# A change to a kernel

A Trainium2 kernel in raw Bass. Each change is traced through the code before it is run; then its result is given, and at the end why.

## The inputs

From the reference program:

~~~python
kernel_name = 'mk_seq_preln_d4_jaxref_r8_d91d40'
~~~

The reference program's inputs, by name, type and shape:

~~~text
L0_attn_x: float32 [4, 512, 128]
L0_attn_w_qkv: float32 [384, 128]
L0_attn_w_o: float32 [128, 128]
L0_ffn_q_node_w: float32 [15, 128]
L0_ffn_q_node_b: float32 [15]
L0_ffn_q_w1: float32 [16, 128, 64]
L0_ffn_q_b1: float32 [16, 64]
L0_ffn_q_w2: float32 [16, 64, 128]
L0_ffn_q_b2: float32 [16, 128]
L0_ffn_k_node_w: float32 [15, 128]
L0_ffn_k_node_b: float32 [15]
L0_ffn_k_w1: float32 [16, 128, 64]
L0_ffn_k_b1: float32 [16, 64]
L0_ffn_k_w2: float32 [16, 64, 128]
L0_ffn_k_b2: float32 [16, 128]
L0_ffn_v_node_w: float32 [15, 128]
L0_ffn_v_node_b: float32 [15]
L0_ffn_v_w1: float32 [16, 128, 64]
L0_ffn_v_b1: float32 [16, 64]
L0_ffn_v_w2: float32 [16, 64, 128]
L0_ffn_v_b2: float32 [16, 128]
L1_attn_Wq: float32 [128, 128]
L1_attn_Wk: float32 [128, 128]
L1_attn_Wv: float32 [128, 128]
L1_attn_Wout: float32 [128, 128]
L1_attn_bout: float32 [128]
L1_ffn_router_w: float32 [128, 16]
L1_ffn_router_b: float32 [16]
L1_ffn_w_gate: float32 [16, 128, 176]
L1_ffn_w_up: float32 [16, 128, 176]
L1_ffn_w_down: float32 [16, 176, 128]
L1_ffn_sw_gate: float32 [128, 176]
L1_ffn_sw_up: float32 [128, 176]
L1_ffn_sw_down: float32 [176, 128]
L2_attn_in_proj_w: float32 [256, 128]
L2_attn_conv_w: float32 [128, 1, 4]
L2_attn_conv_b: float32 [128]
L2_attn_x_proj_w: float32 [33, 128]
L2_attn_dt_proj_w: float32 [128, 1]
L2_attn_dt_proj_b: float32 [128]
L2_attn_A_log: float32 [128, 16]
L2_attn_out_proj_w: float32 [128, 128]
L2_ffn_Wg: float32 [128, 8]
L2_ffn_W1: float32 [8, 128, 256]
L2_ffn_W2: float32 [8, 128, 256]
L2_ffn_W3: float32 [8, 256, 128]
L3_attn_W_in: float32 [128, 128]
L3_attn_b_in: float32 [128]
L3_attn_W_gx: float32 [128, 128]
L3_attn_b_gx: float32 [128]
L3_attn_W_ga: float32 [128, 128]
L3_attn_b_ga: float32 [128]
L3_attn_a_param: float32 [128]
L3_attn_W_out: float32 [128, 128]
L3_attn_b_out: float32 [128]
L3_ffn_weight: float32 [8, 128, 128]
L3_ffn_bias: float32 [8, 128]
L3_ffn_router_weight: float32 [8, 128]
L3_ffn_router_bias: float32 [8]
~~~

## The kernel

This version passes the check below. Parts that the changes do not touch are left out, as marked.

~~~python
from contextlib import ExitStack
import numpy as np
import concourse.bass as bass
from concourse import mybir
F32 = mybir.dt.float32
BF16 = mybir.dt.bfloat16
U32 = mybir.dt.uint32
ALU = mybir.AluOpType
ACT = mybir.ActivationFunctionType
AX = mybir.AxisListType
P = 128
D = 128
NB, S = 4, 512
TT = S // P
NTOK = NB * S
EPS = 1e-5
DEPTH, LEAF_W = 4, 64
LEAVES, NODES = 2 ** DEPTH, 2 ** DEPTH - 1
HCH = LEAVES * LEAF_W // P
OFF_PATH = 2.0 ** 60
SCALE0 = float(np.float32(1.0) / np.sqrt(D).astype(np.float32))
HEADS, DH = 16, 8
SCALE1 = float(DH ** (-0.25))
GROUPS = HEADS // 4
PARTS = 3
MROW = PARTS * PARTS * DH
KSTACK = 96
E1, F1, K1 = 16, 176, 2
F1R = F1 - P
CAP = int(np.ceil(1.25 * NTOK * K1 / E1))
NSTATE, DCONV = 16, 4
E2, H2 = 8, 256
E3 = 8
TREES = ("q", "k", "v")
def shape_constants():
    import ml_dtypes
    bf = ml_dtypes.bfloat16
    eye = np.eye(P, dtype=np.float32)
    center = (eye - np.float32(1.0 / D)).astype(np.float32)
    mean = np.full((P, P), 1.0 / D, np.float32)
    ones = np.ones((P, P), np.float32)
    path = np.zeros((P, 3, LEAVES), np.float32)
    for leaf in range(LEAVES):
        node = 0
        for step in range(DEPTH):
            bit = leaf >> (DEPTH - 1 - step) & 1
            for f in range(3):
                path[32 * f + node, f, leaf] = 1.0 if bit else -1.0
                if not bit:
                    path[32 * f + NODES, f, leaf] += 1.0
            node = 2 * node + 1 + bit
        path[[32 * f + NODES for f in range(3)], range(3), leaf] -= DEPTH
    leafpath = np.zeros((P, P), np.float32)
    for f in range(3):
        leafpath[:, 32 * f:32 * f + LEAVES] = path[:, f]
    offpath = np.zeros((P, 3, HCH, P), np.float32)
    for c in range(HCH):
        for row in range(P):
            offpath[:, :, c, row] = path[:, :, 2 * c + row // LEAF_W] * OFF_PATH
    pick = np.zeros((KSTACK, 32, P), np.float32)
    for n in range(32):
        pick[[n, 32 + n, 64 + n], n] = 1.0
    rowsum = np.zeros((P, P), np.float32)
    for j in range(4):
        rowsum[32 * j + DH, 32 * j:32 * j + 32] = 1.0
    before = np.triu(np.ones((P, P), np.float32), 1)
    iota = np.broadcast_to(np.arange(16, dtype=np.float32), (P, 16)).copy()
    return {
        "c_eye": eye, "c_center": center, "c_mean": mean, "c_ones": ones, "c_leafpath": leafpath.astype(bf),
        "c_offpath": offpath.astype(bf), "c_pick": pick.astype(bf), "c_rowsum": rowsum,
        "c_before": before, "c_iota": iota,
    }
def build(nc, a, out, upto=99):
    with ExitStack() as ctx:
        held = {}
        ctx.enter_context(nc.allow_non_contiguous_dma(reason="a bias goes one element to a partition"))
        def sb(name, shape, dt=F32):
            return ctx.enter_context(nc.sbuf_tensor("sb_" + name, shape, dt))
        def sem(name):
            if name not in held:
                held[name] = ctx.enter_context(nc.semaphore(name))
            return held[name]
        psum = ctx.enter_context(nc.psum_tensor("psum", [P, 8, S], F32))
        x = sb("x", [P, NB, S])
        h = sb("h", [P, NB, S])
        eye, center, mean, ones = (sb(n, [P, P]) for n in ("eye", "center", "mean", "ones"))
        rowsum, before, iota = sb("rowsum", [P, P]), sb("before", [P, P]), sb("iota", [P, 16])
# ... lines 88 to 90 left out
        eps = sb("eps", [P, 1])
        one = sb("one", [P, 1])
        WV0, WO0, WQ1, WK1, WV1, WO1, WX2, WZ2, WOUT2, WSSM, WROUT3, WNODE = range(12)
        wT = sb("wT", [P, 12, D])
        nodeT = wT[:, WNODE, :]
        WIDE = sb("wide", [P, 6 * LEAVES * LEAF_W])
# ... lines 97 to 120 left out
        W_IN, W_GX, W_GA, W_OUT = range(4)
        w_3 = sb("w_3", [P, 4, D])
        b_3 = sb("b_3", [P, 4])
# ... lines 124 to 129 left out
        top_at = sb("top_at", [P, TT, 8], U32)
        top_f = sb("top_f", [P, TT, 8])
        chosen = sb("chosen", [P, TT, 16])
        weight = sb("weight", [P, TT, 16])
        earlier = sb("earlier", [P, TT + 1, 16])
        small = sb("small", [P, 8, TT])
        wparts = sb("wparts", [KSTACK, S], BF16)
        SCR = 12800
        scr = sb("scr", [P, SCR])
        def view(at, n, dt=F32):
            return scr[:, at:at + n] if dt is F32 else scr[:, at:at + n].bitcast(dt)
        squares = view(0, NB * S).rearrange("p (b s) -> p b s", b=NB)
        std = view(NB * S, NB * S).rearrange("p (b s) -> p b s", b=NB)
        wraw = view(4096, 12 * D).rearrange("p (n d) -> p n d", n=12)
        rows = view(8192, NB * TT * D).rearrange("p (t d) -> p t d", d=D)
        part_r, lt = view(10244, S)[0:32], view(10756, S)
        part_b = view(11268, S // 2, BF16)[0:32]
        hidden = view(0, HCH * S).rearrange("p (c s) -> p c s", c=HCH)
        qT0, kT0, v0 = view(4096, S), view(4608, S), view(5120, S)
        probs0 = view(5632, 2 * S).rearrange("p (r s) -> p r s", r=2)
        probsT0 = view(6656, TT * S).rearrange("p (k s) -> p k s", k=TT)
        gates = view(8704, S // 2, BF16)
        leaf = view(8960, S)
        token_sum, value_sum, attn0 = view(0, NB), view(4, NB), view(8, NB)
        expT = view(0, 8192).rearrange("p (r j k s) -> p r j k s", r=2, j=4, k=2)
        qrem, krem = view(8192, S), view(8704, S)
        qparts = view(9216, 768, BF16).rearrange("p (i s) -> p i s", i=PARTS)
        kparts = view(9984, 768, BF16).rearrange("p (i s) -> p i s", i=PARTS)
        vT1 = view(10752, S)
        mrem = view(10752, S)
# ... lines 160 to 181 left out
        xw, gx, ga, dec, drv, st3 = (view(n * S, S) for n in range(6))
        sel3 = view(0, S)
        picked = view(512, 2 * S).rearrange("p (r s) -> p r s", r=2)
        q_bounce = nc.dram_tensor("q_bounce", [PARTS, P, S], BF16, kind="Internal").ap()
        k_bounce = nc.dram_tensor("k_bounce", [PARTS, P, S], BF16, kind="Internal").ap()
        x_ready, ln_done = sem("x_ready"), sem("ln_done")
        ATTN0, FFN0, ATTN1, FFN1, ATTN2, FFN2, ATTN3, FFN3 = range(8)
        def x_before(stage):
            return NB * (stage + 1)
        def turn(k, b):
            return b + NB * (k - 1)
        block = ctx.enter_context(nc.Block())
        @block.sync
        def _(sp):
            sp.dma_start(eye[:], a["c_eye"]).then_inc(sem("eye_loaded"), 16)
            xr = a["L0_attn_x"].rearrange("b (t p) d -> p (b t) d", p=P)
            sp.dma_start(rows, xr).then_inc(sem("rows_loaded"), 16)
            for t, n in ((center, "c_center"), (mean, "c_mean"), (ones, "c_ones")):
                sp.dma_start(t[:], a[n]).then_inc(sem("ln_consts"), 16)
            sp.wait_ge(sem("cleared"), 3)
            square = {WV0: a["L0_attn_w_qkv"][2 * D:3 * D, :], WO0: a["L0_attn_w_o"], WQ1: a["L1_attn_Wq"], WK1: a["L1_attn_Wk"],
                      WV1: a["L1_attn_Wv"], WO1: a["L1_attn_Wout"], WX2: a["L2_attn_in_proj_w"][0:D, :],
                      WZ2: a["L2_attn_in_proj_w"][D:2 * D, :], WOUT2: a["L2_attn_out_proj_w"], WSSM: a["L2_attn_x_proj_w"],
                      WROUT3: a["L3_ffn_router_weight"]}
            for n, src in square.items():
                sp.dma_start(wraw[0:src.shape[0], n, :], src).then_inc(sem("wraw_loaded"), 16)
            for f, name in enumerate(TREES):
                sp.dma_start(wraw[32 * f:32 * f + NODES, WNODE, :], a[f"L0_ffn_{name}_node_w"]).then_inc(sem("wraw_loaded"), 16)
            def column(name):
                return a[name].rearrange("(n o) -> n o", o=1)
            groups = {}
            def load(group, dst, src):
                groups[group] = groups.get(group, 0) + 16
                sp.dma_start(dst, src).then_inc(sem(group), 16)
            load("trees_loaded", leafpath[:], a["c_leafpath"])
            load("trees_loaded", offpath[:], a["c_offpath"])
            for f, name in enumerate(TREES):
                load("trees_loaded", node_b[32 * f:32 * f + NODES, :], column(f"L0_ffn_{name}_node_b"))
                load("trees_loaded", b2[32 * f:32 * f + LEAVES, f, :], a[f"L0_ffn_{name}_b2"])
# ... lines 221 to 223 left out
            load("attn1_loaded", rowsum[:], a["c_rowsum"])
            sp.wait_ge(sem("cleared"), N_CLEARED)
            load("attn1_loaded", bout1[:], column("L1_attn_bout"))
            load("ffn1_loaded", before[:], a["c_before"])
# ... lines 228 to 258 left out
            sp.wait_ge(sem("wT_ready"), 3)
# ... lines 260 to 263 left out
            if upto >= ATTN1:
                with sp.Fori(0, NB) as b:
# ... lines 266 to 270 left out
                    for i in range(PARTS):
                        for j in range(PARTS):
                            r = DH * (PARTS * i + j)
                            sp.dma_start(qstack[r:r + DH, :, :], q_bounce[i].rearrange("(h d) s -> d h s", d=DH)).then_inc(sem("stacked"), 16)
                            sp.dma_start(kstack[r:r + DH, :, :], k_bounce[j].rearrange("(h d) s -> d h s", d=DH)).then_inc(sem("stacked"), 16)
                    sp.wait_ge(sem("mparts_ready"), b + 1)
                    for i in range(PARTS):
                        sp.dma_start(qstack[96 + i:97 + i, :, :], mparts[0:HEADS, i, :]).then_inc(sem("max_stacked"), 16)
            if upto >= FFN0:
                sp.wait_ge(x_ready, x_before(ATTN1))
            if upto >= FFN0:
                load("ffn2_loaded", w1_2, a["L2_ffn_W1"].rearrange("e d n -> d e n"))
                load("ffn2_loaded", w2_2, a["L2_ffn_W2"].rearrange("e d n -> d e n"))
                load("ffn2_loaded", w3_2, a["L2_ffn_W3"].rearrange("e (k p) n -> p e k n", p=P))
                load("ffn2_loaded", wg2[:], a["L2_ffn_Wg"])
            orr = out.rearrange("(t p) d -> p t d", p=P)
            for b in range(NB):
                sp.wait_ge(sem("out_rows"), b + 1)
                sp.dma_start(orr[:, b * TT:(b + 1) * TT, :], rows[:, b * TT:(b + 1) * TT, :]).then_inc(sem("stored"), 16)
            sp.wait_ge(sem("stored"), 16 * NB)
            if upto < 7:
                for g, n in groups.items():
                    sp.wait_ge(sem(g), n)
        @block.gpsimd
        def _(pool):
            clears = [(wraw, 0.0), (b2[:], 0.0), (node_b[:], 0.0), (eps[:], EPS), (one[:], 1.0), (woT[:], 0.0),
                      (rest[:], 0.0), (down1[:], 0.0), (v32[:], 0.0), (qstack[64:P, :, :], 0.0), (kstack[64:96, :, :], 0.0),
                      (kstack[96:P, :, :], 1.0), (wparts[:], 0.0), (earlier[:, 0, :], 0.0), (bias3[:], 0.0), (router1_b[:], 0.0),
                      (router3_b[:], 0.0)]
            assert len(clears) == N_CLEARED - 1
            for n, (t, value) in enumerate(clears):
                if n >= 1:
                    pool.wait_ge(sem("cleared"), n)
                pool.memset(t, value).then_inc(sem("cleared"), 1)
            pool.wait_ge(sem("cleared"), N_CLEARED - 1)
            pool.memset(v32[:, :, :, DH], 1.0).then_inc(sem("cleared"), 1)
            if upto < ATTN2:
                return
            with pool.Fori(0, NB) as b:
                for n in range(NSTATE):
                    r = n % 2
                    pool.wait_ge(sem("b_spread"), b * NSTATE + n + 1)
                    if n == 0:
                        pool.wait_ge(sem("dtx_ready"), b + 1)
                    if n >= 2:
                        pool.wait_ge(sem("scanned"), b * NSTATE + n - 1)
                    nc.gpsimd.tensor_tensor(drive[:, r, :], dtx, bcast_b[:, r, :], ALU.mult).then_inc(sem("drive_ready"), 1)
        @block.tensor
        def _(pe):
            def bank(n, m=S):
                return psum[:, n, 0:m]
            def mm(out_, w, r, start=True, stop=True, **kw):
                return nc.tensor.matmul(out_, w, r, start=start, stop=stop, **kw)
            def layer_norm(s):
                for half in range(2):
                    pe.wait_ge(x_ready, x_before(s))
                    if s == 0 and half == 0:
                        pe.wait_ge(sem("ln_consts"), 48)
                        pe.wait_ge(sem("wT_ready"), 3)
                    for k in range(2):
                        m = mm(bank(4 * half + k), center[:], x[:, 2 * half + k, :])
                    m.then_inc(sem("ln_centered"), 1)
                for half in range(2):
                    pe.wait_ge(sem("ln_squared"), 2 * s + half + 1)
                    for k in range(2):
                        m = mm(bank(4 * half + 2 + k), mean[:], squares[:, 2 * half + k, :])
                    m.then_inc(sem("ln_var"), 1)
            def stage_norm(s):
                layer_norm(s)
                pe.wait_ge(ln_done, 2 * s + 2)
            pe.wait_ge(sem("eye_loaded"), 16)
            pe.wait_ge(sem("rows_loaded"), 16)
            for b in range(NB):
                for t in range(TT):
                    m = nc.tensor.transpose(psum[:, b, t * P:(t + 1) * P], rows[:, b * TT + t, :], eye[:])
                m.then_inc(sem("x_turned"), 1)
            pe.wait_ge(sem("wraw_loaded"), 16 * (11 + 3))
            for k in range(3):
                for t in range(4):
                    m = nc.tensor.transpose(psum[:, 4 + k, t * P:(t + 1) * P], wraw[:, 4 * k + t, :], eye[:])
                m.then_inc(sem("w_turned"), 1)
            stage_norm(ATTN0)
            pe.wait_ge(sem("wT_ready"), 3)
            pe.wait_ge(sem("token_sums"), 1)
            mm(psum[:, 0, 0:NB], wT[:, WV0, :], token_sum).then_inc(sem("attn0_mm"), 1)
            pe.wait_ge(sem("attn0_out"), 1)
            mm(psum[:, 1, 0:NB], wT[:, WO0, :], value_sum).then_inc(sem("attn0_mm"), 1)
            if upto >= FFN0:
                stage_norm(FFN0)
                pe.wait_ge(sem("trees_loaded"), 16 * (2 + 15))
                n_hid = 3 * HCH
                with pe.Fori(0, NB) as b:
                    pe.wait_ge(x_ready, b + x_before(FFN0))
                    mm(bank(6), nodeT, h[:, b, :]).then_inc(sem("scored0"), 1)
                    pe.wait_ge(sem("gates_ready"), b + 1)
                    mm(bank(7), leafpath[:], gates).then_inc(sem("counted0"), 1)
                    def out_of(i):
                        f, c = divmod(i, HCH)
                        pe.wait_ge(sem("hid_act" if i % 2 == 0 else "hid_dve"), b * (n_hid // 2) + i // 2 + 1)
                        if f < 2:
                            m = mm(bank(3 + f), w2[f][:, c, :], hidden[:, c, :], c == 0, False)
# ... lines 372 to 385 left out
                        m.then_inc(sem("tree_out"), 1)
# ... lines 387 to 401 left out
                        def attend(t):
                            pe.wait_ge(sem("probs0"), b * TT + t + 1)
                            if t >= 2:
                                pe.wait_ge(sem("probsT0"), b * TT + t - 1)
                            for k in range(TT):
                                m = nc.tensor.transpose(psum[:, (2, 6)[t % 2], k * P:(k + 1) * P], probs0[:, t % 2, k * P:(k + 1) * P], eye[:])
                            m.then_inc(sem("probs_turned0"), 1)
# ... lines 409 to 441 left out
                    def score_pairs(u):
                        g, p = divmod(u, 2)
                        for j in range(4):
                            n = 4 * u + j
                            if n >= 2:
                                pe.wait_ge(sem("exp1"), b * 32 + n - 1)
                            for k in range(2):
                                kt = 2 * p + k
                                m = mm(bank(2 * (n % 2) + k), kstack[:, 4 * g + j, kt * P:(kt + 1) * P], qstack[:, 4 * g + j, :])
                            m.then_inc(sem("scoresT1"), 1)
                    def values(u):
                        g, p = divmod(u, 2)
                        pe.wait_ge(sem("exp1"), b * 32 + 4 * u + 4)
                        if p == 0 and g >= 2:
                            pe.wait_ge(sem("head_raw_ready"), b * GROUPS + g - 1)
                        for k in range(2):
                            kt = 2 * p + k
                            for j in range(4):
                                m = mm(psum[32 * j:32 * j + 32, 4 + g % 2, :], v32[:, kt, 4 * g + j, :], expT[:, u % 2, j, k, :],
                                       kt == 0, kt == TT - 1, tile_position=(0, 32 * j))
                        m.then_inc(sem("keys_added"), 1)
                    def spread(g):
                        pe.wait_ge(sem("head_raw_ready"), b * GROUPS + g + 1)
                        if g >= 1:
                            pe.wait_ge(sem("head_inv_ready"), b * GROUPS + g)
                        mm(bank(6), rowsum[:], head_raw).then_inc(sem("sum_spread"), 1)
                    def project(g):
                        pe.wait_ge(sem("head_out_ready"), b * GROUPS + g + 1)
                        mm(bank(7), woT[:, g, :], head_out, g == 0, g == GROUPS - 1).then_inc(sem("attn_out1"), 1)
# ... lines 471 to 482 left out
            def turn_logits(k, b, n):
                pe.wait_ge(sem("route_logits"), turn(k, b) + 1)
                for t in range(TT):
                    m = nc.tensor.transpose(psum[:, 1, t * P:(t + 1) * P], lt[:, t * P:(t + 1) * P], eye[:])
                m.then_inc(sem("route_logits_turned"), 1)
            def turn_weights(k, b, n):
                pe.wait_ge(sem("route_weights"), turn(k, b) + 1)
                for t in range(TT):
                    m = nc.tensor.transpose(psum[0:n, 3, t * P:(t + 1) * P], weight[:, t, 0:n], eye[:])
                m.then_inc(sem("route_weights_turned"), 1)
# ... lines 493 to 506 left out
                    def down(e):
                        pe.wait_ge(sem("hid1_ready"), b * NE1 + e + 1)
                        mm(bank(7), down0[:, e, :], hid0[:, e % 2, :], e == 0, False).then_inc(sem("down0_done"), 1)
                        if e % 2 == 1 or e == NE1 - 1:
                            m = mm(bank(7), down1[:, e // 2, :], hid1[:, (e // 2) % 2, :], False, False)
                        if e == NE1 - 1:
                            mm(bank(7), eye[:], h[:, b, :], False, True).then_inc(sem("ffn1_out"), 1)
# ... lines 514 to 541 left out
                    def add_state(n):
                        pe.wait_ge(sem("read_ready"), b * NSTATE + n + 1)
                        mm(bank(6), eye[:], read[:, n % 2, :], n == 0, n == NSTATE - 1).then_inc(sem("y_added"), 1)
# ... lines 545 to 556 left out
            if upto >= FFN2:
                stage_norm(FFN2)
                pe.wait_ge(sem("ffn2_loaded"), 64)
                with pe.Fori(0, NB) as b:
# ... lines 561 to 565 left out
                    NC = 2 * E2
                    def down2(i):
                        e, k = divmod(i, 2)
                        pe.wait_ge(sem("hid2_ready"), b * NC + i + 1)
                        m = mm(bank(7), w3_2[:, e, k, :], hid0[:, i % 2, :], i == 0, i == NC - 1)
                        m.then_inc(sem("down2_done"), 1)
# ... lines 572 to 586 left out
            if upto >= ATTN3:
                stage_norm(ATTN3)
                pe.wait_ge(sem("attn3_loaded"), 16 * 9)
                with pe.Fori(0, NB) as b:
                    pe.wait_ge(x_ready, b + x_before(ATTN3))
                    mm(bank(0), w_3[:, W_IN, :], h[:, b, :]).then_inc(sem("xw_done"), 1)
                    pe.wait_ge(sem("xw_ready"), b + 1)
                    mm(bank(1), w_3[:, W_GX, :], xw)
                    mm(bank(2), w_3[:, W_GA, :], xw).then_inc(sem("gates3_done"), 1)
                    pe.wait_ge(sem("state3_ready"), b + 1)
                    mm(bank(3), w_3[:, W_OUT, :], st3).then_inc(sem("attn_out3"), 1)
            if upto >= FFN3:
                stage_norm(FFN3)
                pe.wait_ge(sem("ffn3_loaded"), 48)
                with pe.Fori(0, NB) as b:
                    pe.wait_ge(x_ready, b + x_before(FFN3))
                    mm(psum[0:E3, 0, :], wT[:, WROUT3, 0:E3], h[:, b, :]).then_inc(sem("route_scored"), 1)
                    turn_logits(3, b, E3)
                    turn_weights(3, b, E3)
# ... lines 606 to 615 left out
                    pe.wait_ge(sem("picked_ready"), b * E3 + E3)
                    mm(bank(7), w_e3[:, E3 - 1, :], picked[:, (E3 - 1) % 2, :], False, True).then_inc(sem("y3_added"), 1)
            pe.wait_ge(x_ready, x_before(min(upto, 7) + 1))
            for b in range(NB):
                for t in range(TT):
# ... lines 621 to 623 left out
        def _(act):
            def bank(n, m=S):
                return psum[:, n, 0:m]
            def f(out_, in_, func, **kw):
                return nc.scalar.activation(out_, in_, func, **kw)
            def layer_norm(s):
                for half in range(2):
                    act.wait_ge(sem("ln_centered"), 2 * s + half + 1)
                    f(squares[:, 2 * half:2 * half + 2, :], psum[:, 4 * half:4 * half + 2, :], ACT.Square).then_inc(sem("ln_squared"), 1)
                for half in range(2):
                    act.wait_ge(sem("ln_var"), 2 * s + half + 1)
                    f(std[:, 2 * half:2 * half + 2, :], psum[:, 4 * half + 2:4 * half + 4, :], ACT.Sqrt, bias=eps[:]).then_inc(sem("ln_std"), 1)
            act.wait_ge(sem("cleared"), 5)
            for k in range(3):
                act.wait_ge(sem("w_turned"), k + 1)
                f(wT[:, 4 * k:4 * k + 4, :], bank(4 + k).rearrange("p (n d) -> p n d", n=4), ACT.Copy).then_inc(sem("wT_ready"), 1)
            layer_norm(ATTN0)
            act.wait_ge(sem("attn0_mm"), 1)
            f(value_sum, psum[:, 0, 0:NB], ACT.Copy).then_inc(sem("attn0_out"), 1)
            act.wait_ge(sem("attn0_mm"), 2)
            f(attn0, psum[:, 1, 0:NB], ACT.Copy).then_inc(sem("attn0_out"), 1)
            if upto >= FFN0:
                layer_norm(FFN0)
                act.wait_ge(sem("trees_loaded"), 16 * (2 + 15))
                n_hid = 3 * HCH
                with act.Fori(0, NB) as b:
                    for i in range(0, n_hid, 2):
                        t, c = divmod(i, HCH)
                        act.wait_ge(sem("hidden0"), b * n_hid + i + 1)
                        if i >= HCH:
                            act.wait_ge(sem("tree_out"), b * 3 + t) if c == 0 else None
                        f(hidden[:, c, :], bank(i % 3), ACT.Relu, bias=b1[:, t, c:c + 1]).then_inc(sem("hid_act"), 1)
                        if i in (HCH + 2, 2 * HCH + 2):
                            act.wait_ge(sem("tree_out"), b * 3 + t)
                            f((qT0, kT0)[t - 1], bank(2 + t), ACT.Copy).then_inc(sem("qkv0_ready"), 1)
                    act.wait_ge(sem("tree_out"), b * 3 + 3)
                    f(v0, bank(5), ACT.Copy).then_inc(sem("qkv0_ready"), 1)
                    def copy_turned(t):
                        act.wait_ge(sem("probs_turned0"), b * TT + t + 1)
                        f(probsT0[:, :, t * P:(t + 1) * P], bank((2, 6)[t % 2]).rearrange("p (k q) -> p k q", k=TT),
                          ACT.Copy).then_inc(sem("probsT0"), 1)
                    for t in range(TT):
                        act.wait_ge(sem("shift0"), b * TT + t + 1)
# ... lines 667 to 731 left out
            if upto >= FFN2:
                layer_norm(FFN2)
                act.wait_ge(sem("logits_cleared"), 2)
                NC = 2 * E2
# ... lines 736 to 771 left out
            for b in range(NB):
                act.wait_ge(sem("out_turned"), b + 1)
                f(rows[:, b * TT:(b + 1) * TT, :], bank(b).rearrange("p (t d) -> p t d", t=TT), ACT.Copy).then_inc(sem("out_rows"), 1)
        @block.vector
        def _(dve):
            v = nc.vector
            def bank(n, m=S):
                return psum[:, n, 0:m]
            class Steps:
                def __init__(self, name, b=0, per=0):
                    self.sem, self.b, self.per, self.n = sem(name), b, per, 0
                def did(self, instruction):
                    instruction.then_inc(self.sem, 1)
                    self.n += 1
                def wait(self):
                    dve.wait_ge(self.sem, self.b * self.per + self.n)
                def then(self, instruction_of):
                    self.wait()
                    self.did(instruction_of())
                def end(self):
                    assert self.n == self.per, self.n
            def layer_norm(s):
                for half in range(2):
                    hv = slice(2 * half, 2 * half + 2)
                    dve.wait_ge(sem("ln_std"), 2 * s + half + 1)
                    v.reciprocal(std[:, hv, :], std[:, hv, :]).then_inc(sem("ln_rstd"), 1)
                    dve.wait_ge(sem("ln_rstd"), 2 * s + half + 1)
                    v.tensor_tensor(h[:, hv, :], psum[:, 4 * half:4 * half + 2, :], std[:, hv, :], ALU.mult).then_inc(ln_done, 1)
            def add_to_x(b, n):
                v.tensor_tensor(x[:, b, :], bank(n), x[:, b, :], ALU.add).then_inc(x_ready, 1)
            for b in range(NB):
                dve.wait_ge(sem("x_turned"), b + 1)
                v.tensor_copy(x[:, b, :], bank(b)).then_inc(x_ready, 1)
            layer_norm(ATTN0)
            dve.wait_ge(ln_done, 2)
            v.reduce_sum(token_sum, h[:], AX.X).then_inc(sem("token_sums"), 1)
            dve.wait_ge(sem("attn0_out"), 2)
            for b in range(NB):
                v.tensor_scalar(x[:, b, :], x[:, b, :], attn0[:, b:b + 1], None, ALU.add).then_inc(x_ready, 1)
            if upto >= FFN0:
                layer_norm(FFN0)
                dve.wait_ge(sem("trees_loaded"), 16 * (2 + 15))
                n_hid = 3 * HCH
                with dve.Fori(0, NB) as b:
                    dve.wait_ge(sem("scored0"), b + 1)
                    v.tensor_scalar(gates, bank(6), node_b[:], 0.0, ALU.add, ALU.is_ge).then_inc(sem("gates_ready"), 1)
                    dve.wait_ge(sem("counted0"), b + 1)
                    v.tensor_scalar(leaf, bank(7), 0.0, None, ALU.is_equal).then_inc(sem("leaf_ready"), 1)
                    for i in range(1, n_hid, 2):
                        t, c = divmod(i, HCH)
                        dve.wait_ge(sem("hidden0"), b * n_hid + i + 1)
                        if t >= 1 and c == 1:
                            dve.wait_ge(sem("tree_out"), b * 3 + t)
                        v.tensor_scalar(hidden[:, c, :], bank(i % 3), b1[:, t, c:c + 1], 0.0, ALU.add, ALU.max).then_inc(sem("hid_dve"), 1)
                    for t in range(TT):
                        dve.wait_ge(sem("scores0"), b * TT + t + 1)
# ... lines 828 to 836 left out
            def cut(b, tag, n, scale, rows_, parts, rem, ready):
                src = psum[rows_, n, :]
                st = Steps(tag + "_cut", b, 3)
                st.did(v.tensor_scalar(parts[rows_, 0, :], src, scale, None, ALU.mult))
                st.then(lambda: v.scalar_tensor_tensor(rem[rows_], src, scale, parts[rows_, 0, :], ALU.mult, ALU.subtract))
                st.then(lambda: v.tensor_copy(parts[rows_, 1, :], rem[rows_]))
                st.wait()
                st.end()
                v.tensor_tensor(parts[rows_, 2, :], rem[rows_], parts[rows_, 1, :], ALU.subtract).then_inc(sem(ready), 1)
            if upto >= ATTN1:
# ... lines 847 to 849 left out
                with dve.Fori(0, NB) as b:
# ... lines 851 to 874 left out
                    dve.wait_ge(sem("attn_out1"), b * GROUPS + GROUPS)
                    v.scalar_tensor_tensor(x[:, b, :], bank(7), bout1[:], x[:, b, :], ALU.add, ALU.add).then_inc(x_ready, 1)
            def weight_parts(k, b, src, n):
                st = Steps("route_cut", turn(k, b), 4)
                st.did(v.tensor_copy(wparts[0:n, :], src))
                st.then(lambda: v.tensor_tensor(part_r[0:n, :], src, wparts[0:n, :], ALU.subtract))
                st.then(lambda: v.tensor_copy(part_b[0:n, :], part_r[0:n, :]))
                st.then(lambda: v.tensor_copy(wparts[32:32 + n, :], part_b[0:n, :]))
                st.end()
                v.tensor_tensor(wparts[64:64 + n, :], part_r[0:n, :], part_b[0:n, :], ALU.subtract).then_inc(sem("route_parts"), 1)
            def two_best(st, n, of):
                st.did(v.memset(top_f[:, :, 0:4], 0.0))
                for t in range(TT):
                    st.did(v.max(top[:, t, :], of(t)))
                st.wait()
                st.did(v.memset(top_f[:, :, 4:8], 0.0))
                for t in range(TT):
                    st.did(v.max_index(top_at[:, t, :], top[:, t, :], of(t)))
                st.then(lambda: v.tensor_copy(top_f[:, :, 0:2], top_at[:, :, 0:2]))
                st.wait()
            def clear_logits(stage, k):
                dve.wait_ge(ln_done, 2 * stage + 2)
                v.memset(lt, 0.0).then_inc(sem("logits_cleared"), 1)
            def best(n, t, k):
                return iota[:, 0:n], top_f[:, t, k:k + 1]
            if upto >= FFN1:
                layer_norm(FFN1)
                dve.wait_ge(sem("ffn1_loaded"), 16 * N_FFN1)
                dve.wait_ge(ln_done, 2 * FFN1 + 2)
                v.memset(hid1, 0.0).then_inc(sem("hid1_cleared"), 1)
                dve.wait_ge(sem("hid1_cleared"), 1)
                clear_logits(FFN1, 1)
                with dve.Fori(0, NB) as b:
                    dve.wait_ge(sem("route_logits_turned"), turn(1, b) + 1)
                    l3 = bank(1).rearrange("p (t e) -> p t e", t=TT)[:, :, 0:E1]
                    st = Steps("r1_step", b, 43)
                    st.did(v.reduce_max(small[:, 0, :], l3, AX.X))
                    st.wait()
                    v.tensor_scalar(small[:, 1, :], small[:, 0, :], -1.0, None, ALU.mult).then_inc(sem("r1_shift"), 1)
                    dve.wait_ge(sem("r1_exp"), b + 1)
                    st.did(v.reciprocal(small[:, 3, :], small[:, 2, :]))
# ... lines 916 to 972 left out
            if upto >= ATTN2:
                layer_norm(ATTN2)
                dve.wait_ge(sem("wT_ready"), 3)
                v.tensor_scalar(dt_rep[:], ones[:], wT[:, WSSM, 2 * NSTATE:2 * NSTATE + 1], None, ALU.mult).then_inc(sem("dt_rep_ready"), 1)
                dve.wait_ge(sem("a_exp"), 1)
                v.tensor_scalar(a_neg[:], a_neg[:], -1.0, None, ALU.mult).then_inc(sem("a_neg_ready"), 1)
                dve.wait_ge(ln_done, 2 * ATTN2 + 2)
                v.memset(xpad[:, 0:DCONV - 1], 0.0).then_inc(sem("xpad_cleared"), 1)
                dve.wait_ge(sem("xpad_cleared"), 1)
                with dve.Fori(0, NB) as b:
                    dve.wait_ge(sem("xin_ready"), b + 1)
                    st = Steps("conv_step", b, DCONV - 1)
                    st.did(v.tensor_scalar(conv, xpad[:, 0:S], conv_w[:, 0:1], conv_b[:], ALU.mult, ALU.add))
# ... lines 986 to 992 left out
                    dve.wait_ge(sem("ssm_done"), b + 1)
                    v.tensor_scalar(dtv, bank(3), dt_w[:], dt_b[:], ALU.mult, ALU.add).then_inc(sem("dtv_ready"), 1)
                    st = Steps("bc_step", b, 4)
                    bcp = psum[0:2 * NSTATE, 2, :]
# ... lines 997 to 1022 left out
            if upto >= FFN2:
                layer_norm(FFN2)
                clear_logits(FFN2, 2)
                NC = 2 * E2
# ... lines 1027 to 1061 left out
            if upto >= ATTN3:
                layer_norm(ATTN3)
                dve.wait_ge(sem("apar_step"), 3)
                v.scalar_tensor_tensor(a_par[:, 1:2], a_par[:, 0:1], 0.0, a_par[:, 1:2], ALU.max, ALU.add).then_inc(sem("apar_ready"), 1)
                dve.wait_ge(sem("apar_ready"), 1)
                v.tensor_scalar(a_par[:, 2:3], a_par[:, 1:2], -8.0, None, ALU.mult).then_inc(sem("apar_ready"), 1)
                v.tensor_scalar(a_par[:, 3:4], a_par[:, 1:2], -16.0, None, ALU.mult).then_inc(sem("apar_ready"), 1)
                with dve.Fori(0, NB) as b:
                    dve.wait_ge(sem("gx_ready"), b + 1)
                    st = Steps("xg_step", b, 2)
                    st.did(v.tensor_tensor(gx, gx, xw, ALU.mult))
                    dve.wait_ge(sem("drv_ready"), b + 1)
                    st.then(lambda: v.tensor_tensor(gx, gx, drv, ALU.mult))
                    st.wait()
                    st.end()
                    v.tensor_tensor_scan(st3, dec, gx, 0.0, ALU.mult, ALU.add).then_inc(sem("state3_ready"), 1)
                    dve.wait_ge(sem("attn_out3"), b + 1)
                    v.scalar_tensor_tensor(x[:, b, :], bank(3), b_3[:, W_OUT:W_OUT + 1], x[:, b, :], ALU.add, ALU.add).then_inc(x_ready, 1)
            if upto >= FFN3:
                layer_norm(FFN3)
                clear_logits(FFN3, 3)
                v.memset(wparts[:], 0.0).then_inc(sem("wparts_cleared"), 1)
                dve.wait_ge(sem("wparts_cleared"), 1)
                with dve.Fori(0, NB) as b:
# ... lines 1086 to 1108 left out
N_CLEARED = 18
N_FFN1 = 3 + 2 + 4 + 6 + 2 + 2 + 1
def kernel(**inputs):
    import concourse.bacc as bacc
    from concourse.bass_utils import run_bass_kernel_spmd
    nc = bacc.Bacc("TRN2", target_bir_lowering=False, num_devices=1)
    arrays = {name: np.ascontiguousarray(value) for name, value in {**inputs, **shape_constants()}.items()}
    args = {name: nc.dram_tensor(name, value.shape, mybir.dt.from_np(value.dtype), kind="ExternalInput").ap()
            for name, value in arrays.items()}
    out = nc.dram_tensor("out", (NTOK, D), F32, kind="ExternalOutput").ap()
    build(nc, args, out)
    result = run_bass_kernel_spmd(nc, [arrays], core_ids=[0])
    return result.results[0]["out"].reshape(NB, S, D)
~~~

## The check

Each version is built for the chip and then run in the instruction-level simulator with its race detector on. The run must end, and the outputs must be finite and agree with the reference within bounds. A version can fail by a data race, a semaphore race, a deadlock, NaN or inf, wrong values, a read of memory that it has not written, or a refusal by the build. The simulator fills memory that was never written with NaN and refuses most reads of bytes that still belong to an earlier tile.

## Change 1, to the kernel above

~~~diff
--- before.py
+++ after.py
@@ -33,8 +33,7 @@
 E3 = 8
 TREES = ("q", "k", "v")
 def shape_constants():
-    import ml_dtypes
-    bf = ml_dtypes.bfloat16
+    bf = mybir.dt.np(BF16)
     eye = np.eye(P, dtype=np.float32)
     center = (eye - np.float32(1.0 / D)).astype(np.float32)
     mean = np.full((P, P), 1.0 / D, np.float32)
@@ -133,13 +132,15 @@
         weight = sb("weight", [P, TT, 16])
         earlier = sb("earlier", [P, TT + 1, 16])
         small = sb("small", [P, 8, TT])
+        ln_std_t, ln_rstd_t = sb("ln_std_t", [P, NB, TT]), sb("ln_rstd_t", [P, NB, TT])
         wparts = sb("wparts", [KSTACK, S], BF16)
         SCR = 12800
         scr = sb("scr", [P, SCR])
         def view(at, n, dt=F32):
             return scr[:, at:at + n] if dt is F32 else scr[:, at:at + n].bitcast(dt)
-        squares = view(0, NB * S).rearrange("p (b s) -> p b s", b=NB)
-        std = view(NB * S, NB * S).rearrange("p (b s) -> p b s", b=NB)
+        squares = view(0, 2 * S).rearrange("p (r s) -> p r s", r=2)
+        centered = view(2 * S, NB * S).rearrange("p (b s) -> p b s", b=NB)
+        diag = view(6 * S, 2 * S).rearrange("p (r s) -> p r s", r=2)
         wraw = view(4096, 12 * D).rearrange("p (n d) -> p n d", n=12)
         rows = view(8192, NB * TT * D).rearrange("p (t d) -> p t d", d=D)
         part_r, lt = view(10244, S)[0:32], view(10756, S)
@@ -150,7 +151,7 @@
         probsT0 = view(6656, TT * S).rearrange("p (k s) -> p k s", k=TT)
         gates = view(8704, S // 2, BF16)
         leaf = view(8960, S)
-        token_sum, value_sum, attn0 = view(0, NB), view(4, NB), view(8, NB)
+        token_sum, value_sum, attn0 = (sb(n, [P, NB]) for n in ("token_sum", "value_sum", "attn0"))
         expT = view(0, 8192).rearrange("p (r j k s) -> p r j k s", r=2, j=4, k=2)
         qrem, krem = view(8192, S), view(8704, S)
         qparts = view(9216, 768, BF16).rearrange("p (i s) -> p i s", i=PARTS)
@@ -209,9 +210,7 @@
                 sp.dma_start(wraw[32 * f:32 * f + NODES, WNODE, :], a[f"L0_ffn_{name}_node_w"]).then_inc(sem("wraw_loaded"), 16)
             def column(name):
                 return a[name].rearrange("(n o) -> n o", o=1)
-            groups = {}
             def load(group, dst, src):
-                groups[group] = groups.get(group, 0) + 16
                 sp.dma_start(dst, src).then_inc(sem(group), 16)
             load("trees_loaded", leafpath[:], a["c_leafpath"])
             load("trees_loaded", offpath[:], a["c_offpath"])
@@ -288,9 +287,6 @@
                 sp.wait_ge(sem("out_rows"), b + 1)
                 sp.dma_start(orr[:, b * TT:(b + 1) * TT, :], rows[:, b * TT:(b + 1) * TT, :]).then_inc(sem("stored"), 16)
             sp.wait_ge(sem("stored"), 16 * NB)
-            if upto < 7:
-                for g, n in groups.items():
-                    sp.wait_ge(sem(g), n)
         @block.gpsimd
         def _(pool):
             clears = [(wraw, 0.0), (b2[:], 0.0), (node_b[:], 0.0), (eps[:], EPS), (one[:], 1.0), (woT[:], 0.0),
@@ -322,22 +318,39 @@
             def mm(out_, w, r, start=True, stop=True, **kw):
                 return nc.tensor.matmul(out_, w, r, start=start, stop=stop, **kw)
             def layer_norm(s):
-                for half in range(2):
-                    pe.wait_ge(x_ready, x_before(s))
-                    if s == 0 and half == 0:
-                        pe.wait_ge(sem("ln_consts"), 48)
-                        pe.wait_ge(sem("wT_ready"), 3)
-                    for k in range(2):
-                        m = mm(bank(4 * half + k), center[:], x[:, 2 * half + k, :])
-                    m.then_inc(sem("ln_centered"), 1)
-                for half in range(2):
-                    pe.wait_ge(sem("ln_squared"), 2 * s + half + 1)
-                    for k in range(2):
-                        m = mm(bank(4 * half + 2 + k), mean[:], squares[:, 2 * half + k, :])
+                n = NB * s
+                def subtract_mean(b):
+                    pe.wait_ge(x_ready, n + b + 1)
+                    if b >= 2:
+                        pe.wait_ge(sem("ln_squared"), n + b - 1)
+                    mm(bank(b % 2), center[:], x[:, b, :]).then_inc(sem("ln_centered"), 1)
+                def variance(b):
+                    pe.wait_ge(sem("ln_squared"), n + b + 1)
+                    if b >= 2:
+                        pe.wait_ge(sem("ln_std"), n + b - 1)
+                    for t in range(TT):
+                        m = mm(psum[:, 2 + b % 2, t:t + 1], squares[:, b % 2, t * P:(t + 1) * P], mean[:, 0:1],
+                               skip_group_check=True)
                     m.then_inc(sem("ln_var"), 1)
+                def spread_rstd(b):
+                    pe.wait_ge(sem("ln_diag"), n + b + 1)
+                    if b >= 2:
+                        pe.wait_ge(ln_done, n + b - 1)
+                    mm(bank(4 + b % 2), ones[:], diag[:, b % 2, :]).then_inc(sem("ln_spread"), 1)
+                if s == 0:
+                    pe.wait_ge(sem("ln_consts"), 48)
+                    pe.wait_ge(x_ready, NB)
+                    pe.wait_ge(sem("wT_ready"), 3)
+                for b in range(NB + 2):
+                    if b < NB:
+                        subtract_mean(b)
+                    if 1 <= b <= NB:
+                        variance(b - 1)
+                    if b >= 2:
+                        spread_rstd(b - 2)
             def stage_norm(s):
                 layer_norm(s)
-                pe.wait_ge(ln_done, 2 * s + 2)
+                pe.wait_ge(ln_done, NB * s + NB)
             pe.wait_ge(sem("eye_loaded"), 16)
             pe.wait_ge(sem("rows_loaded"), 16)
             for b in range(NB):
@@ -352,9 +365,9 @@
             stage_norm(ATTN0)
             pe.wait_ge(sem("wT_ready"), 3)
             pe.wait_ge(sem("token_sums"), 1)
-            mm(psum[:, 0, 0:NB], wT[:, WV0, :], token_sum).then_inc(sem("attn0_mm"), 1)
+            mm(psum[:, 0, 0:NB], wT[:, WV0, :], token_sum[:]).then_inc(sem("attn0_mm"), 1)
             pe.wait_ge(sem("attn0_out"), 1)
-            mm(psum[:, 1, 0:NB], wT[:, WO0, :], value_sum).then_inc(sem("attn0_mm"), 1)
+            mm(psum[:, 1, 0:NB], wT[:, WO0, :], value_sum[:]).then_inc(sem("attn0_mm"), 1)
             if upto >= FFN0:
                 stage_norm(FFN0)
                 pe.wait_ge(sem("trees_loaded"), 16 * (2 + 15))
@@ -594,7 +607,7 @@
                     mm(bank(1), w_3[:, W_GX, :], xw)
                     mm(bank(2), w_3[:, W_GA, :], xw).then_inc(sem("gates3_done"), 1)
                     pe.wait_ge(sem("state3_ready"), b + 1)
-                    mm(bank(3), w_3[:, W_OUT, :], st3).then_inc(sem("attn_out3"), 1)
+                    mm(bank(7), w_3[:, W_OUT, :], st3).then_inc(sem("attn_out3"), 1)
             if upto >= FFN3:
                 stage_norm(FFN3)
                 pe.wait_ge(sem("ffn3_loaded"), 48)
@@ -627,21 +640,26 @@
             def f(out_, in_, func, **kw):
                 return nc.scalar.activation(out_, in_, func, **kw)
             def layer_norm(s):
-                for half in range(2):
-                    act.wait_ge(sem("ln_centered"), 2 * s + half + 1)
-                    f(squares[:, 2 * half:2 * half + 2, :], psum[:, 4 * half:4 * half + 2, :], ACT.Square).then_inc(sem("ln_squared"), 1)
-                for half in range(2):
-                    act.wait_ge(sem("ln_var"), 2 * s + half + 1)
-                    f(std[:, 2 * half:2 * half + 2, :], psum[:, 4 * half + 2:4 * half + 4, :], ACT.Sqrt, bias=eps[:]).then_inc(sem("ln_std"), 1)
+                n = NB * s
+                for b in range(NB + 1):
+                    if b < NB:
+                        act.wait_ge(sem("ln_centered"), n + b + 1)
+                        if b >= 2:
+                            act.wait_ge(sem("ln_var"), n + b - 1)
+                        f(centered[:, b, :], bank(b % 2), ACT.Copy)
+                        f(squares[:, b % 2, :], bank(b % 2), ACT.Square).then_inc(sem("ln_squared"), 1)
+                    if b >= 1:
+                        act.wait_ge(sem("ln_var"), n + b)
+                        f(ln_std_t[:, b - 1, :], psum[:, 2 + (b - 1) % 2, 0:TT], ACT.Sqrt, bias=eps[:]).then_inc(sem("ln_std"), 1)
             act.wait_ge(sem("cleared"), 5)
             for k in range(3):
                 act.wait_ge(sem("w_turned"), k + 1)
                 f(wT[:, 4 * k:4 * k + 4, :], bank(4 + k).rearrange("p (n d) -> p n d", n=4), ACT.Copy).then_inc(sem("wT_ready"), 1)
             layer_norm(ATTN0)
             act.wait_ge(sem("attn0_mm"), 1)
-            f(value_sum, psum[:, 0, 0:NB], ACT.Copy).then_inc(sem("attn0_out"), 1)
+            f(value_sum[:], psum[:, 0, 0:NB], ACT.Copy).then_inc(sem("attn0_out"), 1)
             act.wait_ge(sem("attn0_mm"), 2)
-            f(attn0, psum[:, 1, 0:NB], ACT.Copy).then_inc(sem("attn0_out"), 1)
+            f(attn0[:], psum[:, 1, 0:NB], ACT.Copy).then_inc(sem("attn0_out"), 1)
             if upto >= FFN0:
                 layer_norm(FFN0)
                 act.wait_ge(sem("trees_loaded"), 16 * (2 + 15))
@@ -650,8 +668,8 @@
                     for i in range(0, n_hid, 2):
                         t, c = divmod(i, HCH)
                         act.wait_ge(sem("hidden0"), b * n_hid + i + 1)
-                        if i >= HCH:
-                            act.wait_ge(sem("tree_out"), b * 3 + t) if c == 0 else None
+                        if i >= HCH and c == 0:
+                            act.wait_ge(sem("tree_out"), b * 3 + t)
                         f(hidden[:, c, :], bank(i % 3), ACT.Relu, bias=b1[:, t, c:c + 1]).then_inc(sem("hid_act"), 1)
                         if i in (HCH + 2, 2 * HCH + 2):
                             act.wait_ge(sem("tree_out"), b * 3 + t)
@@ -791,20 +809,28 @@
                 def end(self):
                     assert self.n == self.per, self.n
             def layer_norm(s):
-                for half in range(2):
-                    hv = slice(2 * half, 2 * half + 2)
-                    dve.wait_ge(sem("ln_std"), 2 * s + half + 1)
-                    v.reciprocal(std[:, hv, :], std[:, hv, :]).then_inc(sem("ln_rstd"), 1)
-                    dve.wait_ge(sem("ln_rstd"), 2 * s + half + 1)
-                    v.tensor_tensor(h[:, hv, :], psum[:, 4 * half:4 * half + 2, :], std[:, hv, :], ALU.mult).then_inc(ln_done, 1)
+                n = NB * s
+                for b in range(NB + 1):
+                    if b < NB:
+                        dve.wait_ge(sem("ln_std"), n + b + 1)
+                        v.reciprocal(ln_rstd_t[:, b, :], ln_std_t[:, b, :]).then_inc(sem("ln_rstd"), 1)
+                        dve.wait_ge(sem("ln_rstd"), n + b + 1)
+                        if b >= 2:
+                            dve.wait_ge(sem("ln_spread"), n + b - 1)
+                        for t in range(TT):
+                            m = v.tensor_scalar(diag[:, b % 2, t * P:(t + 1) * P], eye[:], ln_rstd_t[:, b, t:t + 1], None, ALU.mult)
+                        m.then_inc(sem("ln_diag"), 1)
+                    if b >= 1:
+                        dve.wait_ge(sem("ln_spread"), n + b)
+                        v.tensor_tensor(h[:, b - 1, :], centered[:, b - 1, :], bank(4 + (b - 1) % 2), ALU.mult).then_inc(ln_done, 1)
             def add_to_x(b, n):
                 v.tensor_tensor(x[:, b, :], bank(n), x[:, b, :], ALU.add).then_inc(x_ready, 1)
             for b in range(NB):
                 dve.wait_ge(sem("x_turned"), b + 1)
                 v.tensor_copy(x[:, b, :], bank(b)).then_inc(x_ready, 1)
             layer_norm(ATTN0)
-            dve.wait_ge(ln_done, 2)
-            v.reduce_sum(token_sum, h[:], AX.X).then_inc(sem("token_sums"), 1)
+            dve.wait_ge(ln_done, NB)
+            v.reduce_sum(token_sum[:], h[:], AX.X).then_inc(sem("token_sums"), 1)
             dve.wait_ge(sem("attn0_out"), 2)
             for b in range(NB):
                 v.tensor_scalar(x[:, b, :], x[:, b, :], attn0[:, b:b + 1], None, ALU.add).then_inc(x_ready, 1)
@@ -893,14 +919,14 @@
                 st.then(lambda: v.tensor_copy(top_f[:, :, 0:2], top_at[:, :, 0:2]))
                 st.wait()
             def clear_logits(stage, k):
-                dve.wait_ge(ln_done, 2 * stage + 2)
+                dve.wait_ge(ln_done, NB * stage + NB)
                 v.memset(lt, 0.0).then_inc(sem("logits_cleared"), 1)
             def best(n, t, k):
                 return iota[:, 0:n], top_f[:, t, k:k + 1]
             if upto >= FFN1:
                 layer_norm(FFN1)
                 dve.wait_ge(sem("ffn1_loaded"), 16 * N_FFN1)
-                dve.wait_ge(ln_done, 2 * FFN1 + 2)
+                dve.wait_ge(ln_done, NB * FFN1 + NB)
                 v.memset(hid1, 0.0).then_inc(sem("hid1_cleared"), 1)
                 dve.wait_ge(sem("hid1_cleared"), 1)
                 clear_logits(FFN1, 1)
@@ -976,7 +1002,7 @@
                 v.tensor_scalar(dt_rep[:], ones[:], wT[:, WSSM, 2 * NSTATE:2 * NSTATE + 1], None, ALU.mult).then_inc(sem("dt_rep_ready"), 1)
                 dve.wait_ge(sem("a_exp"), 1)
                 v.tensor_scalar(a_neg[:], a_neg[:], -1.0, None, ALU.mult).then_inc(sem("a_neg_ready"), 1)
-                dve.wait_ge(ln_done, 2 * ATTN2 + 2)
+                dve.wait_ge(ln_done, NB * ATTN2 + NB)
                 v.memset(xpad[:, 0:DCONV - 1], 0.0).then_inc(sem("xpad_cleared"), 1)
                 dve.wait_ge(sem("xpad_cleared"), 1)
                 with dve.Fori(0, NB) as b:
@@ -1076,7 +1102,7 @@
                     st.end()
                     v.tensor_tensor_scan(st3, dec, gx, 0.0, ALU.mult, ALU.add).then_inc(sem("state3_ready"), 1)
                     dve.wait_ge(sem("attn_out3"), b + 1)
-                    v.scalar_tensor_tensor(x[:, b, :], bank(3), b_3[:, W_OUT:W_OUT + 1], x[:, b, :], ALU.add, ALU.add).then_inc(x_ready, 1)
+                    v.scalar_tensor_tensor(x[:, b, :], bank(7), b_3[:, W_OUT:W_OUT + 1], x[:, b, :], ALU.add, ALU.add).then_inc(x_ready, 1)
             if upto >= FFN3:
                 layer_norm(FFN3)
                 clear_logits(FFN3, 3)
~~~

### Trace

1. Hunks in order.
- `bf = mybir.dt.np(BF16)` replaces the ml_dtypes import.
- New SBUF tensors `ln_std_t`, `ln_rstd_t` [P, 4, 4].
- `squares` shrinks to scr 0..1024 with two slots. `centered` is scr 1024..3072 and `diag` is 3072..4096 with two slots. `std` is gone.
- `token_sum`, `value_sum`, `attn0` become own tensors.
- The `groups` bookkeeping goes, with its waits under `upto < 7`.
- PE `layer_norm`: per-batch pipeline over banks 0/1, 2/3, 4/5. `stage_norm` waits `NB * s + NB`.
- The attn0 matmuls take `[:]` operands.
- ATTN3 output goes to bank 7 on PE, and DVE reads bank 7.
- ACT `layer_norm` per batch; one `if` is respelled.
- DVE `layer_norm` per batch with `ln_diag` and `ln_spread`; the `ln_done` thresholds are rescaled.

2. Constants and small tensors. `dt.np` is the inverse of the already used `from_np`, and it feeds only `.astype(bf)`. Added space is 2*64 + 3*16 = 176 bytes per partition, small. The default `upto=99` never entered the removed waits.

3. Shapes and arithmetic. Variance: weights `squares[:, b % 2, t*P:(t+1)*P]` are [128 d, 128 tokens] and the moving operand `mean[:, 0:1]` is [128, 1] of 1/128, so the output is [128 tokens, 1] at column t. That is the sum over d of c²/128. Sqrt with `bias=eps[:]` over [128, 4] gives std per token, and the reciprocal gives rstd. `diag` block t is eye times the per-partition rstd. `ones.T @ diag` gives rstd of token t*128+j in column t*128+j of all 128 rows. `h = centered * bank` is then [d, token], as before. DVE takes one PSUM and one SBUF tensor there, which is legal.

4. Do four start=True matmuls in one bank destroy each other? By the Trainium skill on PSUM, `first_mm` clears bits and not data, and an unaccumulated group loses nothing. Columns 0..3 survive. ACT reads `0:TT` only, and all four are written.

5. PE trips with n = 4s. b=0: centre 0 into bank 0 after x_ready n+1. b=1: centre 1 into bank 1; variance 0 after ln_squared n+1 into bank 2. b=2: centre 2 into bank 0 after ln_squared n+1; variance 1; spread 0 after ln_diag n+1 into bank 4. b=3: centre 3 after ln_squared n+2; variance 2 into bank 2 after ln_std n+1; spread 1 into bank 5. b=4: variance 3 after ln_std n+2; spread 2 into bank 4 after ln_done n+1. b=5: spread 3 after ln_done n+2.

6. Can these waits cycle? ACT b=1 needs ln_centered n+2, then ln_var n+1, both from PE trips 0 and 1. ACT b=2 needs ln_centered n+3, whose matmul needs only the first square, then ln_var n+2. ACT b=3 needs ln_centered n+4, behind spread 0, which needs ln_diag n+1, which needs ln_std n+1 from ACT b=1. DVE b=2 needs ln_std n+3 and ln_spread n+1; PE spread 1 needs ln_diag n+2, given in DVE b=1. DVE b=1 finishes on ln_spread n+1, which gives ln_done n+1 for spread 2. DVE b=3 needs ln_spread n+2. PE spread 3 needs ln_diag n+4 and ln_done n+2, given in DVE b=2. DVE b=4 ends on ln_spread n+4. No cycle.

7. Slot reuse. `squares` slot 0 is rewritten at ACT b=2 after ln_var n+1, so variance 0 has read it. Bank 0 is rewritten after ln_squared n+1; that increment sits on Square, issued after the Copy to `centered` on ACT's strict FIFO, so both reads are behind it. Bank 2 returns after Sqrt. `diag` slot 0 is rewritten after ln_spread n+1. Bank 4 returns after ln_done n+1. Each is covered.

8. Does DVE read `centered` with no semaphore of its own? The Copy has no increment. The path is ln_spread, PE's wait on ln_diag, DVE's wait on ln_std, and ACT's Sqrt, issued after Copy and Square; the next Square's ln_squared also follows. The reader is one full round trip behind. `diag`'s first three writes are likewise covered by the fourth's increment on the same in-order engine. The reciprocal to scalar-operand dependency has `dve.wait_ge(sem("ln_rstd"), n + b + 1)`. Square reads only the PSUM bank, not the Copy's output.

9. Removed wait: PE waited `x_before(s)` = n+4, now n+b+1. Previous-stage x updates raise x_ready from n to n+4 in batch order, so x[:, b] is final when centred. What may still run is DVE's last x update while PE writes banks 0..3 and ACT writes scr 0..3072. ATTN3 read bank 3 there, where variance 1 now goes; both ends moved to `bank(7)`, which no norm writes. The next PE write of bank 7 in a later ATTN3 trip follows `pe.wait_ge(x_ready, b + x_before(ATTN3))`, one update per trip, so the preceding read is finished. ATTN1's last update reads bank 7. FFN1 and FFN2 accumulate into bank 7. The output banks of FFN0 and ATTN2 are left out.

10. ATTN0 to FFN0: DVE reads `attn0` for x updates 1..3 while ACT may already write squares at scr 0. The old view at 8..12 would have been overwritten; `attn0` now has its own tensor. Bank 1, read by ACT for attn0_out 2, is done before x_ready reaches 5, which gates PE.

11. Scratch left by ATTN3: `st3` is 2560..3072, inside `centered`. ACT writes `centered` only after ln_centered, a matmul issued after the one that reads `st3`; matmuls finish in program order. DVE's scan ended before state3_ready. In ATTN1 `expT` is read only by PE matmuls, equally earlier. DVE's `diag` writes come behind DVE's own updates and behind the PE centre matmul.

12. Stage 0: PE waits ln_consts 48, x_ready 4 (banks 0..3 read) and wT_ready 3 (banks 4..6 read). DVE reads `eye` without an eye_loaded wait, but x_turned follows PE's `pe.wait_ge(sem("eye_loaded"), 16)`. `wraw` at 4096 begins where `diag` ends. `eps` is covered by `act.wait_ge(sem("cleared"), 5)`.

13. Thresholds: ln_done totals 4 per stage, and the printed waits `NB * stage + NB`, ATTN2, FFN1 and `dve.wait_ge(ln_done, NB)` match. No printed wait keeps the old scale. Each norm semaphore has one incrementing engine. The respelled `if` in ACT is equivalent.

14. Weighing: no fault follows from the printed lines. The riskiest access is the early write of banks 0..3 and scratch beside the previous stage's last x update; `bank(7)` in ATTN3 and the separate `attn0` close the printed cases. The unseen FFN0 and ATTN2 output banks leave some doubt. A pass is expected.

Verdict before the run: it passes the check (chance of passing: 83 in 100).

### Result

The version passed the check.

## Why change 1 passed

A near version failed with a data race:

~~~text
RaceCondition: Single-core race (core 0)
WRITE(sb_scr) without proper synchronization with prior op READ(sb_scr) which is DVE instruction #31, but this WRITE is only synchronized with DVE instructions through #30.
Prior Instruction I-2993 : DVE TensorScalarPtr out=[dt.float32@sb_x_set+512:[[2048, 128], [1, 512]]] in=[dt.float32@sb_x_set+512:[[2048, 128], [1, 512]], dt.float32@sb_scr_set+9:[[12800, 128], [1, 1]]] op0=AluOpType.add reverse0=False op1=AluOpType.bypass reverse1=False apply_transpose=False is_tensor_scalar_addr=False is_scalar_tensor_tensor=False is_tensor_tensor_scan=False negate_second_output=False  update:S[x_ready]++1
[cut]
~~~

From that version to this one:

~~~diff
--- before.py
+++ after.py
@@ -152,5 +152,5 @@
         gates = view(8704, S // 2, BF16)
         leaf = view(8960, S)
-        token_sum, value_sum, attn0 = view(0, NB), view(4, NB), view(8, NB)
+        token_sum, value_sum, attn0 = (sb(n, [P, NB]) for n in ("token_sum", "value_sum", "attn0"))
         expT = view(0, 8192).rearrange("p (r j k s) -> p r j k s", r=2, j=4, k=2)
         qrem, krem = view(8192, S), view(8704, S)
@@ -366,7 +366,7 @@
             pe.wait_ge(sem("wT_ready"), 3)
             pe.wait_ge(sem("token_sums"), 1)
-            mm(psum[:, 0, 0:NB], wT[:, WV0, :], token_sum).then_inc(sem("attn0_mm"), 1)
+            mm(psum[:, 0, 0:NB], wT[:, WV0, :], token_sum[:]).then_inc(sem("attn0_mm"), 1)
             pe.wait_ge(sem("attn0_out"), 1)
-            mm(psum[:, 1, 0:NB], wT[:, WO0, :], value_sum).then_inc(sem("attn0_mm"), 1)
+            mm(psum[:, 1, 0:NB], wT[:, WO0, :], value_sum[:]).then_inc(sem("attn0_mm"), 1)
             if upto >= FFN0:
                 stage_norm(FFN0)
@@ -658,7 +658,7 @@
             layer_norm(ATTN0)
             act.wait_ge(sem("attn0_mm"), 1)
-            f(value_sum, psum[:, 0, 0:NB], ACT.Copy).then_inc(sem("attn0_out"), 1)
+            f(value_sum[:], psum[:, 0, 0:NB], ACT.Copy).then_inc(sem("attn0_out"), 1)
             act.wait_ge(sem("attn0_mm"), 2)
-            f(attn0, psum[:, 1, 0:NB], ACT.Copy).then_inc(sem("attn0_out"), 1)
+            f(attn0[:], psum[:, 1, 0:NB], ACT.Copy).then_inc(sem("attn0_out"), 1)
             if upto >= FFN0:
                 layer_norm(FFN0)
@@ -831,5 +831,5 @@
             layer_norm(ATTN0)
             dve.wait_ge(ln_done, NB)
-            v.reduce_sum(token_sum, h[:], AX.X).then_inc(sem("token_sums"), 1)
+            v.reduce_sum(token_sum[:], h[:], AX.X).then_inc(sem("token_sums"), 1)
             dve.wait_ge(sem("attn0_out"), 2)
             for b in range(NB):
~~~

The riskiest spot is between ATTN0 and FFN0. The old norm held PE at `pe.wait_ge(x_ready, x_before(s))`, which is 8 for FFN0, so all four DVE updates had read `attn0` before ACT wrote any squares. The new norm waits for `n + b + 1`, which is 5 for batch 0. That covers only the first update. ACT can then write `squares[:, 0, :]`, scr 0..512, while DVE is still adding `attn0[:, 1:2]`.

The near version kept `attn0` at `view(8, NB)`. Its message shows this: the prior read is the add to `sb_x_set+512` (batch 1) with scalar `sb_scr_set+9`, which is `attn0` column 1, and the write is ordered only through DVE #30, one instruction before that read. The cut message does not name the writer; it is likely ACT's first FFN0 Square.

Here `attn0` comes from `sb(n, [P, NB])`, so the two accesses no longer share bytes. The rule comes from the message and the code: a wait on a count orders a write only behind the instructions that the count covers.

The same early start could have met ATTN3's read of bank 3; the change moves both ends to `bank(7)`, which the norm never writes.

On a chip. No chip run of this version is shown, and a pass in the simulator leaves that open.

The trace in hindsight. The forecast was right. Step 10 decided it: `attn0` read in x updates 1..3 "while ACT may already write squares at scr 0". One number is false. Step 9 says that during DVE's last x update "ACT writes scr 0..3072"; batch 3 is centred only after `x_ready` reaches n+4, so `centered` can then be filled only to 2560. Its conclusion stands. The other waits and ranges recount correctly. Step 9 left the output banks of FFN0 and ATTN2 open, their lines being left out; the pass settles that doubt for the simulator's run.

To carry over. When a full-stage wait is split into per-batch waits, list the small scratch views that the previous stage's later batches still read, and check that the new early writes do not cover their bytes.
